# A change to a kernel

A Trainium2 kernel in raw Bass. Each change is traced through the code before it is run; then its result is given, and at the end why.

## The inputs

From the reference program:

~~~python
kernel_name = 'mk_perceiver_d1_seqx_r8_88a35f'
~~~

The reference program's inputs, by name, type and shape:

~~~text
x: float32 [16, 64, 256]
ctx_2048: float32 [16, 128, 256]
itok_BxS_0_1023: int32 [16, 64]
L0_xattn_W_kvc: float32 [256, 64]
L0_xattn_W_dq: float32 [256, 96]
L0_xattn_W_uq: float32 [96, 2048]
L0_xattn_W_qr: float32 [96, 1024]
L0_xattn_W_uk: float32 [64, 2048]
L0_xattn_W_kr: float32 [64, 64]
L0_xattn_W_uv: float32 [64, 2048]
L0_xattn_W_o: float32 [2048, 256]
L0_attn_W_qkv: float32 [768, 256]
L0_attn_b_qkv: float32 [768]
L0_attn_W_out: float32 [256, 256]
L0_attn_b_out: float32 [256]
L0_ffn_router_w: float32 [256, 64]
L0_ffn_router_bias: float32 [64]
L0_ffn_wg: float32 [64, 256, 64]
L0_ffn_wu: float32 [64, 256, 64]
L0_ffn_wd: float32 [64, 64, 256]
L0_ffn_swg: float32 [2, 256, 256]
L0_ffn_swu: float32 [2, 256, 256]
L0_ffn_swd: float32 [2, 256, 256]
~~~

## The kernel

This version passes the check below. Parts that the changes do not touch are left out, as marked.

~~~python
from contextlib import ExitStack
import concourse.bass as bass
from concourse import mybir
ALU = mybir.AluOpType
ACT = mybir.ActivationFunctionType
F32 = mybir.dt.float32
BF16 = mybir.dt.bfloat16
I32 = mybir.dt.int32
U32 = mybir.dt.uint32
AX = mybir.AxisListType
P = 128
NB, LQ, D = 16, 64, 256
LK = 128
N = NB * LQ
NT = N // P
BT = P // LQ
DC = D // P
H, HD = 16, 128
KVC, QC, R = 64, 96, 64
HALF = R // 2
LOOKBACK = 8
XSCALE = float((HD + R) ** -0.5)
HPAIR = H // 2
SD = D // H
ASCALE = float(SD ** -0.5)
NEG = -1e30
# ... lines 27 to 42 stand in the diff
            return stack.enter_context(nc.sbuf_tensor(name, shape, dt))
        def sem(name):
            return stack.enter_context(nc.semaphore(name))
        x_sb = sb("x_sb", [P, NT, D])
        ctx_sb = sb("ctx_sb", [P, BT, D])
# ... lines 48 to 53 left out
        rope_k_sb = sb("rope_k_sb", [P, 2, BT * LK])
# ... lines 55 to 60 left out
        QN = sb("QN", [P, H, KVC + R])
        QN_flat = QN[:, :, :].rearrange("p a b -> p (a b)")
        QT = sb("QT", [P, BT, H, LQ])
        QT_flat = QT[:, :, :, :].rearrange("p a b c -> p (a b c)")
        xpT = sb("xpT", [P, BT, HPAIR, P])
        xpT_flat = xpT[:, :, :, :].rearrange("p a b c -> p (a b c)")
        big = sb("big", [P, 8192 + H * HD])
# ... lines 68 to 77 left out
        ident = sb("ident", [P, P])
# ... lines 79 to 83 left out
        uvo_sb = sb("uvo_sb", [P, H // 4, 2, D])
# ... lines 85 to 89 left out
        e_iota = sb("e_iota", [P, E])
# ... lines 91 to 93 left out
        mv = sb("mv", [P, 2, 2])
        rstd = sb("rstd", [P, 2, 2])
        xn = sb("xn", [P, D])
# ... lines 97 to 100 left out
        kr_a = sb("kr_a", [P, BT * LK])
        kr_b = sb("kr_b", [P, BT * LK])
        kv_nat = sb("kv_nat", [P, BT, KVC + 1])
        rt_b = sb("rt_b", [P, H, R])
        x_max = sb("x_max", [P, BT, HPAIR])
        x_rec = sb("x_rec", [P, BT, HPAIR])
        xp = sb("xp", [P, BT, HPAIR, LK])
        ON = sb("ON", [P, BT, HPAIR, KVC])
        OT = sb("OT", [P, H // 4, 2, BT, LQ])
        held_p = sb("held_p", [P, NT])
# ... lines 111 to 115 left out
        qbd = sb("qbd", [P, BT, DC, P // SD, LQ])
# ... lines 117 to 121 left out
        aOT = sb("aOT", [P, 2, BT, LQ])
        xT = sb("xT", [P, DC, NT, P])
        logit = sb("logit", [P, NT, E])
# ... lines 125 to 131 stand in the diff
        row_s = sb("row_s", [P, 3, NT])
# ... lines 133 to 154 stand in the diff
            a_stat a_aggr a_veps a_rstd a_norm a_nT_pe a_nT a_qk_pe a_q a_k a_qbd a_v_pe a_v
# ... lines 156 to 167 stand in the diff
        segr = seg.rearrange("b q -> (b q)").rearrange("(t p) -> p t", p=P)
        setup_groups = []
        def setup_group(after, work, dst, src):
            setup_groups.append((after, work, dst, src))
            return len(setup_groups)
# ... lines 173 to 202 left out
        def interleave(steps, t_x, t_a):
            for kind, what in ORDER:
                t = t_x if kind == "x" else t_a
                if t is not None and (kind, what) in steps:
                    steps[(kind, what)](t)
        def run_tiles(eng, steps):
            interleave(steps, 0, None)
            interleave(steps, 1, 0)
# ... lines 211 to 239 stand in the diff
            sp.dma_start(w_uk_sb, w_uk).then_inc(ld_w1, 16)
            sp.dma_start(w_uv_sb, w_uv).then_inc(ld_w1, 16)
            sp.dma_start(w_o_sb, w_o.rearrange("(h p) d -> p h d", p=HD)).then_inc(ld_w1, 16)
            sp.dma_start(x_sb[:, :, :], xr).then_inc(ld_x, 16)
            sp.dma_start(rope_k_sb[KVC:P, :, :], rope_k).then_inc(ld_small, 16)
            sp.dma_start(rope_q_sb[:, :, :], rope_q).then_inc(ld_small, 16)
            sp.dma_start(bqk_sb[:, :], b_qkv[0:2 * D].rearrange("(c p) -> p c", p=P), allow_slow_non_contiguous=True).then_inc(ld_small, 16)
            sp.dma_start(bv_sb[:, :], b_qkv[2 * D:3 * D].rearrange("(o d) -> o d", o=1).to_broadcast([P, D])).then_inc(ld_small, 16)
            sp.dma_start(bout_sb[:, :], b_out.rearrange("(o d) -> o d", o=1).to_broadcast([P, D])).then_inc(ld_small, 16)
            sp.dma_start(rb_sb[:, :], router_b.rearrange("(o e) -> o e", o=1).to_broadcast([P, E])).then_inc(ld_r, 16)
            sp.dma_start(rw_sb[:, :, :], router_w.rearrange("(p c) e -> p c e", c=DC)).then_inc(ld_r, 16)
            sp.dma_start(ctx_sb[:, :, :], ctxr[0]).then_inc(ld_ctx, 16)
            with sp.Fori(1, NT) as t:
# ... lines 253 to 269 stand in the diff
            g.memset(ident[:, :], 0.0).then_inc(zeroed, 1)
            g.memset(ones_f[:, :], 1.0).then_inc(zeroed, 1)
            g.memset(pick[:, :, :, :], 0.0).then_inc(zeroed, 1)
            g.memset(causal[:, :, :], 0.0).then_inc(zeroed, 1)
            g.memset(half_neg[:, :], -0.5).then_inc(zeroed, 1)
            g.memset(kv_nat[:, :, KVC:KVC + 1], 1.0).then_inc(consts, 1)
            g.memset(v_nat[:, :, 2 * SD:2 * SD + 1], 1.0).then_inc(consts, 1)
            g.iota(key_iota[:, :], pattern=[[1, LK]], base=0, channel_multiplier=0,
# ... lines 278 to 284 stand in the diff
                g.affine_select(out=pick[:, b, :, :], in_=pick[:, b, :, :], compare_op=ALU.not_equal,
                                fill=1.0, base=-LQ * b, pattern=[[0, 2], [-1, LQ]],
                                channel_multiplier=1).then_inc(consts, 1)
            g.affine_select(out=causal[:, :, :], in_=causal[:, :, :], compare_op=ALU.is_ge,
                            fill=NEG, base=0, pattern=[[-LQ, BT], [-1, LQ]],
                            channel_multiplier=1).then_inc(consts, 1)
            g.affine_select(out=head_of[:, :], in_=ones_f[:, 0:P // SD], compare_op=ALU.is_ge,
                            fill=0.0, base=0, pattern=[[-SD, P // SD]],
                            channel_multiplier=1).then_inc(mask_step, 1)
            pool.wait_ge(mask_step, 1)
            g.affine_select(out=head_of[:, :], in_=head_of[:, :], compare_op=ALU.is_ge,
                            fill=0.0, base=SD - 1, pattern=[[SD, P // SD]],
                            channel_multiplier=-1).then_inc(consts, 1)
# ... lines 298 to 303 left out
                g.tensor_tensor(QN[:, 0:hh, KVC:], QN[:, 0:hh, KVC:], rt_b[:, 0:hh, :], ALU.add).then_inc(S["x_qn0"], 1)
# ... lines 305 to 317 left out
            def a_resb(t):
# ... lines 319 to 321 left out
                if isinstance(t, int) and t == 0:
                    pool.wait_ge(ld_small, 96)
                g.tensor_tensor(x_sb[:, t, :], x_sb[:, t, :], bout_sb[:, :], ALU.add).then_inc(S["a_resb"], 1)
            run_tiles(pool, {("x", 1): x_rstd, ("x", 8): x_qn,
                             ("a", 0): a_rstd, ("a", 2): a_qbd, ("a", 3): a_resb})
# ... lines 327 to 350 stand in the diff
            dist2 = rt_b[:, :, :].rearrange("p h r -> p (h r)").rearrange("p (t k) -> p t k", t=NT)
            v.tensor_tensor(dist, key_iota[:, :].unsqueeze(1).to_broadcast([P, NT, LK]),
                            seg_f[:, :].unsqueeze(2).to_broadcast([P, NT, LK]), ALU.subtract).then_inc(masks, 1)
            dve.wait_ge(masks, 2)
            v.tensor_scalar(dist2, dist, 0.0, NEG, ALU.is_gt, ALU.mult).then_inc(masks, 1)
            v.tensor_scalar(dist, dist, float(-LOOKBACK), NEG, ALU.is_lt, ALU.mult).then_inc(masks, 1)
            dve.wait_ge(masks, 4)
            v.tensor_tensor(neg_mask[:, :, :], dist, dist2, ALU.add).then_inc(masks, 1)
            dve.wait_ge(masks, 5)
            dve.wait_ge(ld_w2, 16 * W2_LOADS)
            v.tensor_scalar(w_kr_rot[:, 0:HALF], w_kr_sb[:, HALF:R], -1.0, None, ALU.mult).then_inc(masks, 1)
            v.tensor_copy(w_kr_rot[:, HALF:R], w_kr_sb[:, 0:HALF]).then_inc(masks, 1)
            def su_copy(dst, src):
                v.tensor_copy(dst, src).then_inc(su_ev, 1)
# ... lines 365 to 370 stand in the diff
                v.bn_stats(stats[:, k, :], x_sb[:, t, :]).then_inc(S[pre + "_stat"], 1)
                done(dve, pre + "_stat", t)
                v.memset(held[:, :], 0.0)
                v.bn_aggr(mv[:, k, :], stats[:, k, :]).then_inc(S[pre + "_aggr"], 1)
                done(dve, pre + "_aggr", t)
                v.tensor_scalar(rstd[:, k, 0:1], mv[:, k, 1:2], EPS, None, ALU.add).then_inc(S[pre + "_veps"], 1)
            def norm_apply(t, k, pre, dst, reader):
                done(dve, pre + "_rstd", t)
                done(dve, reader, t - 1)
                v.tensor_scalar(dst[:, :], x_sb[:, t, :], mv[:, k, 0:1], rstd[:, k, 1:2],
                                ALU.subtract, ALU.mult).then_inc(S[pre + "_norm"], 1)
# ... lines 382 to 384 left out
            def x_nT(t):
                done(dve, "x_nT_pe", t)
                done(dve, "x_qcT_pe", t - 1)
                v.tensor_copy(xnT[:, :, :], bank(1)[:, 0:DC * P].rearrange("p (c n) -> p c n", c=DC)).then_inc(S["x_nT"], 1)
            def x_qcT(t):
                done(dve, "x_qcT_pe", t)
                done(dve, "x_qr_pe", t - 1)
# ... lines 392 to 398 stand in the diff
                v.tensor_tensor(KK[KVC:P, :, :], kr_a[KVC:P, :].rearrange("p (b k) -> p b k", b=BT),
                                kr_b[KVC:P, :].rearrange("p (b k) -> p b k", b=BT), ALU.add).then_inc(S["x_kr"], 1)
            def x_rope(t):
                done(dve, "x_qr_pe", t)
                done(dve, "x_qt_pe3", t - 1)
                hh = H // 2
                for n, b in enumerate((4, 0)):
# ... lines 406 to 412 stand in the diff
                        last = v.tensor_tensor(rt_b[:, hs, lo:lo + HALF], src[:, :, hi:hi + HALF], sin, ALU.mult)
                    last.then_inc(S[f"x_sin{n}"], 1)
                done(dve, "x_sin1", t)
                v.tensor_tensor(QN[:, hh:, KVC:], QN[:, hh:, KVC:], rt_b[:, hh:, :], ALU.add).then_inc(S["x_qn1"], 1)
            def x_soft(t, b):
                s = ps[:, 2 * b:2 * b + 2, :].rearrange("p a (h k) -> p (a h) k", k=LK)
                done(dve, f"x_s{b}_pe", t)
                v.tensor_reduce(x_max[:, b, :], s, AX.X, ALU.max).then_inc(S[f"x_mx{b}"], 1)
# ... lines 421 to 468 left out
            def a_on(t):
# ... lines 470 to 475 left out
                for par in range(2):
                    rows = slice(LQ * par, LQ * par + LQ)
# ... lines 478 to 481 left out
            def a_res(t):
                done(dve, "a_y_pe", t)
                done(dve, "a_resb", t)
                v.tensor_tensor(x_sb[:, t, :], x_sb[:, t, :], bank(6)[:, 0:D], ALU.add).then_inc(S["a_res"], 1)
            run_tiles(dve, {
                ("x", 1): x_norm, ("x", 2): x_nT, ("a", 0): a_stats, ("x", 4): x_qcT, ("a", 0.5): a_norm, ("a", 1): a_nT,
                ("x", 6): x_kr, ("a", 3): a_v, ("x", 8): x_rope, ("a", 4): a_soft,
                ("x", 10): lambda t: x_soft(t, 0), ("x", 11): lambda t: x_soft(t, 1),
                ("x", 12): lambda t: x_ph(t, 0), ("x", 14): lambda t: x_ph(t, 1),
                ("x", 13): lambda t: x_on(t, 0), ("a", 6): a_on,
# ... lines 492 to 498 stand in the diff
            def link(ins):
                steps[0] += 1
                ins.then_inc(route, 1)
                dve.wait_ge(route, steps[0])
# ... lines 503 to 507 left out
            link(v.tensor_reduce(row_s[:, 0, :], logit[:, :, :], AX.X, ALU.max))
            link(v.tensor_tensor(logit[:, :, :], logit[:, :, :], over_e(row_s[:, 0, :]), ALU.subtract))
            for t in range(NT):
                link(v.max(top_v[:, t, :], biased[:, t, :]))
# ... lines 512 to 545 stand in the diff
            act.dma_start(seg_i[:, :], segr, allow_slow_non_contiguous=True).then_inc(ld_small, 16)
            for dst, src in (
                    (w_kvc_sb[:, :, :], w_kvc.rearrange("(c p) n -> p c n", p=P)),
# ... lines 549 to 557 left out
            def x_ctxT(t):
                done(act, "x_ctxT_pe", t)
                done(act, "x_kvT_pe", t - 1)
                s.copy(ctxT[:, :, :, :], bank(0).rearrange("p (c b k) -> p c b k", c=DC, b=BT)).then_inc(S["x_ctxT"], 1)
            def x_kvT(t):
                done(act, "x_kvT_pe", t)
                done(act, "x_s1_pe", t - 1)
                s.copy(KK[0:KVC, :, :], bank(2)[0:KVC, 0:BT * LK].rearrange("p (b k) -> p b k", b=BT)).then_inc(S["x_kvT"], 1)
            def x_kvn(t):
# ... lines 567 to 573 stand in the diff
                done(act, "x_qt_pe3", t - 1)
                s.copy(QN[:, :, 0:KVC], ps[:, 2:4, :].rearrange("p a (h c) -> p (a h) c", c=KVC)).then_inc(S["x_q"], 1)
# ... lines 576 to 625 left out
            for t in range(NT):
                done(act, "r_T_pe", t)
# ... lines 628 to 651 stand in the diff
            pe.wait_ge(sorted_out, DC)
            def tr(dst, src):
                return m.transpose(dst, src, ident[0:src.shape[0], 0:src.shape[0]])
            for n, (after, work, _, _) in enumerate(setup_groups):
                if max(after, n - 7) > 0:
                    pe.wait_ge(su_ev, max(after, n - 7))
# ... lines 658 to 681 left out
            def x_qcT(t):
# ... lines 683 to 688 left out
            def x_kr(t):
# ... lines 690 to 692 left out
            def x_kvn(t):
# ... lines 694 to 698 left out
            def x_q(t):
# ... lines 700 to 718 left out
            def x_s(t, b):
                if b == 0:
                    done(pe, "x_kr", t)
                for a in range(2):
# ... lines 723 to 725 left out
                    for h in range(4):
                        p = 4 * a + h
                        m.matmul(bank(2 * b + a)[:, h * LK:(h + 1) * LK],
                                 QT[:, b, 2 * p:2 * p + 2, :], KK[:, b, :], start=(h == 0), stop=False,
                                 skip_group_check=True)
# ... lines 731 to 785 left out
            def a_s(t):
                pe.wait_ge(S["a_qbd"], 4 * t + 4)
                done(pe, "a_k", t)
                for b in range(BT):
                    for p in range(HPAIR):
                        c, h = divmod(2 * p, P // SD)
                        m.matmul(bank(5 + b)[:, p * LQ:(p + 1) * LQ], qbd[:, b, c, h:h + 2, :],
                                 kT[:, c, b * LQ:(b + 1) * LQ], start=(p == 0), stop=False,
                                 skip_group_check=True)
# ... lines 795 to 805 left out
            def a_o(t):
# ... lines 807 to 809 left out
                for b in range(BT):
                    rows = slice(LQ * b, LQ * b + LQ)
# ... lines 812 to 833 left out
                ("x", 16): lambda t: x_ot(t, 0), ("x", 17): lambda t: x_ot(t, 1), ("y", 18): x_y})
            pe.wait_ge(ld_r, 32)
# ... lines 836 to 842 stand in the diff
                done(pe, "r_T", t)
                for c in range(DC):
                    last = m.matmul(bank(1)[:, t * E:(t + 1) * E], xT[:, c, t, :], rw_sb[:, c, :],
# ... lines 846 to 895 stand in the diff
    ang = np.arange(LK, dtype=np.float32)[:, None] * inv
    cos = np.concatenate([np.cos(ang)] * 2, axis=1).astype(np.float32)
    sin = np.concatenate([np.sin(ang)] * 2, axis=1).astype(np.float32)
    keys = np.stack([np.tile(cos.T, (1, BT)), np.tile(sin.T, (1, BT))], axis=1)
# ... lines 900 to 910 stand in the diff
    from concourse import mybir as _mybir
    from concourse.bass_utils import run_bass_kernel_spmd as _run
# ... lines 913 to 923 stand in the diff
~~~

## The check

Each version is built for the chip and then run in the instruction-level simulator with its race detector on. The run must end, and the outputs must be finite and agree with the reference within bounds. A version can fail by a data race, a semaphore race, a deadlock, NaN or inf, wrong values, a read of memory that it has not written, or a refusal by the build. The simulator fills memory that was never written with NaN and refuses most reads of bytes that still belong to an earlier tile. The race detector takes semaphore waits and drains, with what follows from them, as order. Queue order serves between TensorE's matmuls and transposes, except in the row-tile case below; on another engine it does not order a compute instruction's write after an earlier compute instruction's read, whatever the distance. It also counts as data races, when nothing orders them, two engines on one PSUM bank and 32-partition quadrant, reads included; two matmuls from different row tiles of one tiling mode into one bank and quadrant; and two Pool instructions in which different Q7 cores both read or both write the same 16 partitions, the cores being counted from each operand's start partition. A wait on an engine's compute instruction covers its earlier compute instructions. Most reads of SBUF or PSUM bytes last written under another tensor's name are refused, padding included.

## Change 1, to the kernel above

~~~diff
--- before.py
+++ after.py
@@ -27,16 +27,26 @@
 EPS = 1e-5
 E, F, TOPK = 64, 64, 4
 NSH, HS = 2, 256
-EG = 512 // F
-NG = E // EG
+CAP = P
+SLOTS = N * TOPK
+NBLK = (SLOTS + E * (CAP - 1)) // CAP
+QB = 4
+QBUF = 3
+NQ = -(-NBLK // (QB * QBUF)) * QBUF
+NBLK = NQ * QB
+WROW = 2 * DC * F + D // 2
+GB = 8
+CHOSEN_STEPS = 4 + 2 * NT + 1 + TOPK + 4
+EID_STEPS = CHOSEN_STEPS + 5 + 2 * (E.bit_length() - 1) + 5
+RANKS_AT, EID_AT = 1, 3
+LEAD = 2
 W2_LOADS = 6
-ROUTE_STEPS = 4 + 2 * NT + 1 + 2 * TOPK - 1 + 4
 ORDER = [("x", 1), ("y", 18), ("x", 2), ("a", 0), ("x", 3), ("x", 4), ("a", 0.5), ("x", 5), ("x", 6),
          ("x", 7), ("a", 1), ("x", 8), ("a", 2), ("a", 3), ("x", 9), ("a", 4), ("x", 10), ("x", 11),
          ("a", 5), ("x", 12), ("x", 12.5), ("a", 6), ("x", 13), ("x", 14), ("a", 7), ("x", 16),
          ("x", 15), ("a", 8), ("x", 17)]
 def build(nc, x, ctx, seg, w_kvc, w_dq, w_uq, w_qr, w_uk, w_kr, w_uv, w_o, w_qkv, b_qkv, w_out,
-          b_out, router_w, router_b, wg, wu, wd, swg, swu, swd, rope_k, rope_q, out):
+          b_out, router_w, router_b, w_exp, swg, swu, swd, rope_k, rope_q, out, xs, ys):
     stack = ExitStack()
     with stack:
         def sb(name, shape, dt=F32):
@@ -125,7 +135,8 @@
         biased = sb("biased", [P, NT, E])
         comb = sb("comb", [P, NT, E])
         chosen = sb("chosen", [P, NT, E])
-        is_j = sb("is_j", [P, NT, E])
+        picked = sb("picked", [P, NT, E])
+        slot_of = sb("slot_of", [P, NT, E])
         top_v = sb("top_v", [P, NT, 8])
         top_i = sb("top_i", [P, NT, 8], U32)
         top_f = sb("top_f", [P, NT, 8])
@@ -133,22 +144,49 @@
         silu = sb("silu", [P, 2, 512])
         hid = sb("hid", [P, 2, 512])
         hidT = sb("hidT", [P, 2, 512])
-        comb_g = comb[:, :, :].rearrange("p t (r e) -> p t r e", e=EG)
         GW = 512 * DC
-        gbuf = [big[:, 3 * GW * k:3 * GW * (k + 1)] for k in range(2)]
+        shared = big[:, 0:3 * GW]
+        part_iota = sb("part_iota", [P, 1])
+        tri = sb("tri", [P, P], BF16)
+        ones_b = sb("ones_b", [P, P], BF16)
+        slot_f = sb("slot_f", [P, TOPK, NT])
+        slot_u = sb("slot_u", [P, TOPK, NT], U32)
+        gate_j = sb("gate_j", [P, TOPK, NT])
+        cnt_i = sb("cnt_i", [P, 2, E], I32)
+        cnt_f = sb("cnt_f", [P, 3, E])
+        eid_col = sb("eid_col", [P, 1])
+        eid_i = sb("eid_i", [1, P], I32)
+        w_blk = big[:, 3 * GW:3 * GW + QBUF * QB * WROW].rearrange("p (k j n) -> p k j n", k=QBUF, j=QB)
+        spare = big[:, 3 * GW + QBUF * QB * WROW:]
+        sil_q = spare[:, 0:QB * F].rearrange("p (j f) -> p j f", j=QB)
+        hid_q = spare[:, 256:256 + 2 * QB * F].rearrange("p (j r f) -> p j r f", j=QB, r=2)
+        hT_q = spare[:, 768:768 + QB * P]
+        chosen_b = sb("chosen_b", [P, NT, E], BF16)
+        ZW = 2048
+        zeros = big[:, 3 * GW:3 * GW + ZW]
+        x_blk = [QT_flat[:, 1024:2048], xpT_flat[:, 0:1024], xpT_flat[:, 1024:2048]]
+        y_blk = [QN_flat[:, 0:1024], QN_flat[:, 1024:2048], QT_flat[:, 0:1024]]
+        xT_q = rt_b[:, :, :].rearrange("p h r -> p (h r)")
+        x3 = xp[:, :, :, :].rearrange("p a b c -> p (a b c)").rearrange("p (t d) -> p t d", t=NT)
+        is_all = qbd[:, :, :, :, :].rearrange("p a b c d -> p (a b c d)").rearrange(
+            "p (j t e) -> p j t e", j=TOPK, t=NT)
+        y_got = uvo_sb[:, :, :, :].rearrange("p a b c -> p (a b c)").rearrange("p (k d) -> p k d", k=GB)
         ps = stack.enter_context(nc.psum_tensor("ps", [P, 8, 512], F32))
         def bank(b):
             return ps[:, b, :]
         ld_r = sem("ld_r")
-        ld_g = [sem("ld_g0"), sem("ld_g1")]
-        route, route_ex = sem("route"), sem("route_ex")
-        ld_x, ld_ctx, ld_w1, ld_w2, ld_small, ld_ffn, ld_wd, st_out = (sem(n) for n in (
-            "ld_x", "ld_ctx", "ld_w1", "ld_w2", "ld_small", "ld_ffn", "ld_wd", "st_out"))
+        ld_shared, zero_done, scattered = (sem(n) for n in ("ld_shared", "zero_done", "scattered"))
+        route, route_ex, rank_pe, eid_pe, slots_ready, eid_ready = (sem(n) for n in (
+            "route", "route_ex", "rank_pe", "eid_pe", "slots_ready", "eid_ready"))
+        ld_q = [sem(f"ld_q{k}") for k in range(QBUF)]
+        st_y = [sem(f"st_y{k}") for k in range(QBUF)]
+        got = [sem(f"got{k}") for k in range(GB)]
+        ld_x, ld_ctx, ld_w1, ld_w2, ld_small, st_out = (sem(n) for n in (
+            "ld_x", "ld_ctx", "ld_w1", "ld_w2", "ld_small", "st_out"))
         zeroed, consts, masks, mask_step = (sem(n) for n in ("zeroed", "consts", "masks", "mask_step"))
         su_pe, su_ev, sorted_out = sem("su_pe"), sem("su_ev"), sem("sorted_out")
         names = """x_stat x_aggr x_veps x_rstd x_norm x_nT_pe x_nT x_ctxT_pe x_ctxT x_kvT_pe x_kvT
-            x_qcT_pe x_qcT x_kr_pe x_kra x_krb x_kr x_kvn_pe x_kvn x_q_pe x_q x_qr_pe x_cos0 x_cos1
-            x_sin0 x_sin1 x_qn0 x_qn1 x_qt_pe0 x_qt_pe1 x_qt_pe2 x_qt_pe3 x_qt0 x_qt1 x_qt2 x_qt3
+            x_qcT_pe x_qcT x_kr_pe x_krb x_kr x_kvn_pe x_kvn x_q_pe x_q x_qr_pe x_sin0 x_sin1 x_qn0 x_qn1 x_qt_pe0 x_qt_pe1 x_qt_pe2 x_qt_pe3 x_qt0 x_qt1 x_qt2 x_qt3
             x_s0_pe x_s1_pe x_mx0 x_mx1 x_sub0 x_sub1 x_exp0 x_exp1
             x_pl0_pe x_ph0_pe x_pl1_pe x_ph1_pe x_pl0 x_ph0 x_pl1 x_ph1
             x_o0_pe x_o1_pe x_rec0 x_rec1 x_on0 x_on1 x_ot0_pe x_ot1_pe x_ot0 x_ot1 x_y_pe x_res
@@ -156,12 +194,16 @@
             a_s_pe a_mx a_sub a_exp a_pl_pe a_ph_pe a_pl a_ph a_o_pe a_rec a_on a_ot_pe a_ot
             a_y_pe a_res a_resb
             r_stat r_aggr r_veps r_rstd r_norm r_T_pe r_T r_l_pe""".split()
-        names += ["f_gu_pe", "f_silu", "f_hid", "f_comb", "f_hT_pe", "f_hT", "f_y_pe", "f_acc"]
+        names += ["f_gu_pe", "f_silu", "f_hid", "f_hT_pe", "f_hT", "f_y_pe", "f_acc", "q_xT_pe", "q_xT",
+                  "q_up_pe", "q_silu", "q_hid", "q_hT_pe", "q_hT", "q_down_pe", "q_y", "combined"]
         S = {n: sem(n) for n in names}
         def done(eng, name, t):
             if isinstance(t, int) and t < 0:
                 return
             eng.wait_ge(S[name], t + 1)
+        ZEROS = NBLK * CAP * D // P // ZW
+        def g_not_first(g):
+            return not isinstance(g, int) or g >= QBUF
         xr = x.rearrange("b q d -> (b q) d").rearrange("(t p) d -> p t d", p=P)
         outr = out.rearrange("b q d -> (b q) d").rearrange("(t p) d -> p t d", p=P)
         ctxr = ctx.rearrange("(t b) k d -> t k b d", b=BT)
@@ -211,29 +253,27 @@
             with eng.Fori(2, NT) as t:
                 interleave(steps, t, t - 1)
             interleave(steps, None, NT - 1)
-        def gates(k):
-            b = gbuf[k]
-            return b[:, 0:GW], b[:, GW:2 * GW], b[:, 2 * GW:3 * GW].rearrange("p (n d) -> p n d", d=D)
-        def load_shared(sp):
-            gate, up, down = gates(0)
-            for dst, src in ((gate, swg), (up, swu)):
-                sp.dma_start(dst.rearrange("p (s n) -> p s n", s=NSH),
-                             src.rearrange("s (p c) h -> p s (c h)", c=DC)).then_inc(ld_g[0], 16)
-            sp.dma_start(down, swd.rearrange("s (n p) d -> p (s n) d", p=P)).then_inc(ld_g[0], 16)
-        def load_group(sp, k, r):
-            gate, up, down = gates(k)
-            for dst, src in ((gate, wg), (up, wu)):
-                src = src.rearrange("(r e) (p c) f -> r p e (c f)", e=EG, c=DC)
-                sp.dma_start(dst.rearrange("p (e n) -> p e n", e=EG), src[r]).then_inc(ld_g[k], 16)
-            src = wd.rearrange("(r n j) f d -> r (j f) n d", n=EG // 2, j=2)
-            sp.dma_start(down, src[r]).then_inc(ld_g[k], 16)
-        def run_units(eng, step):
-            for tile in range(NT):
-                step(tile, 0, tile)
-            with eng.Fori(0, NG // 2) as i:
-                for k in range(2):
-                    for tile in range(NT):
-                        step(NT * (2 * i + 1 + k) + tile, (2 * i + 1 + k, (1 + k) % 2), tile)
+        def halves(buf):
+            return buf[:, 0:GW], buf[:, GW:2 * GW], buf[:, 2 * GW:3 * GW].rearrange("p (n d) -> p n d", d=D)
+        def run_quads(eng, step):
+            for g in range(QBUF):
+                step(g, g, 0)
+            with eng.Fori(1, NQ // QBUF - 1) as i:
+                for k in range(QBUF):
+                    step(QBUF * i + k, k, i)
+            for g in range(NQ - QBUF, NQ):
+                step(g, g % QBUF, g // QBUF)
+        def shared_hidden(eng, ops, u):
+            k = u % 2
+            done(eng, "f_silu", u)
+            done(eng, "f_hT_pe", u - 2)
+            done(eng, "f_hid", u - 1)
+            ops.tensor_tensor(hid[:, k, :], silu[:, k, :], bank(2 + k), ALU.mult).then_inc(S["f_hid"], 1)
+        def shared_result(eng, ops, u):
+            done(eng, "f_y_pe", u)
+            done(eng, "f_acc", u - 1)
+            ops.tensor_tensor(x_sb[:, u, :], x_sb[:, u, :], bank(6)[:, 0:D],
+                              ALU.add).then_inc(S["f_acc"], 1)
         @block.sync
         def _(sp):
             sp.dma_start(w_uq_sb, w_uq).then_inc(ld_w1, 16)
@@ -253,17 +293,32 @@
                 done(sp, "x_ctxT_pe", t - 1)
                 sp.dma_start(ctx_sb[:, :, :], ctxr[t]).then_inc(ld_ctx, 16)
             sp.wait_ge(su_ev, len(setup_groups))
-            load_shared(sp)
-            load_group(sp, 1, 0)
-            with sp.Fori(0, NG // 2 - 1) as i:
-                for k in range(2):
-                    done(sp, "f_y_pe", NT * (2 * i + k) + NT - 1)
-                    load_group(sp, k, 2 * i + k + 1)
-            done(sp, "f_y_pe", NT * (NG - 2) + NT - 1)
-            load_group(sp, 0, NG - 1)
-            done(sp, "f_acc", NT * (NG + 1) - 1)
-            sp.dma_start(outr, x_sb[:, :, :]).then_inc(st_out, 16)
-            sp.wait_ge(st_out, 16)
+            gate, up, down = halves(shared)
+            for dst, src in ((gate, swg), (up, swu)):
+                sp.dma_start(dst.rearrange("p (s n) -> p s n", s=NSH),
+                             src.rearrange("s (p c) h -> p s (c h)", c=DC)).then_inc(ld_shared, 16)
+            sp.dma_start(down, swd.rearrange("s (n p) d -> p (s n) d", p=P)).then_inc(ld_shared, 16)
+            sp.wait_ge(su_ev, len(setup_groups) + 1)
+            xs_flat = xs.rearrange("(p r) d -> p (r d)", p=P)
+            for n in range(ZEROS):
+                sp.dma_start(xs_flat[:, n * ZW:(n + 1) * ZW], zeros).then_inc(zero_done, 16)
+            def load_quad(g, k, _):
+                if g_not_first(g):
+                    done(sp, "q_down_pe", g - QBUF)
+                for j in range(QB):
+                    e = sp.value_load(eid_i[0:1, bass.ds(QB * g + j, 1)], min_val=0, max_val=E - 1)
+                    sp.dma_start(w_blk[:, k, j, :], w_exp[bass.ds(e, 1), :, :].rearrange("o p n -> p (o n)")).then_inc(ld_q[k], 16)
+                if isinstance(g, int) and g == 0:
+                    sp.wait_ge(scattered, 16 * TOPK * NT)
+                sp.dma_start(x_blk[k].rearrange("p (j d) -> p j d", j=QB),
+                             xs.rearrange("(g j p) d -> g p j d", j=QB, p=P)[g]).then_inc(ld_q[k], 16)
+            sp.wait_ge(zero_done, 16 * ZEROS)
+            sp.wait_ge(eid_ready, 1)
+            run_quads(sp, load_quad)
+            for t in range(NT):
+                done(sp, "combined", TOPK * t + TOPK - 1)
+                sp.dma_start(outr[:, t, :], x_sb[:, t, :]).then_inc(st_out, 16)
+            sp.wait_ge(st_out, 16 * NT)
         @block.gpsimd
         def _(pool):
             g = nc.gpsimd
@@ -278,7 +333,12 @@
                    allow_small_or_imprecise_dtypes=True).then_inc(consts, 1)
             g.iota(e_iota[:, :], pattern=[[1, E]], base=0, channel_multiplier=0,
                    allow_small_or_imprecise_dtypes=True).then_inc(consts, 1)
-            pool.wait_ge(zeroed, 5)
+            g.memset(ones_b[:, :], 1.0).then_inc(zeroed, 1)
+            g.iota(part_iota[:, :], pattern=[[0, 1]], base=0, channel_multiplier=1,
+                   allow_small_or_imprecise_dtypes=True).then_inc(consts, 1)
+            pool.wait_ge(zeroed, 6)
+            g.affine_select(out=tri[:, :], in_=ones_b[:, :], compare_op=ALU.is_ge, fill=0.0,
+                            base=-1, pattern=[[1, P]], channel_multiplier=-1).then_inc(consts, 1)
             g.affine_select(out=ident[:, :], in_=ident[:, :], compare_op=ALU.not_equal, fill=1.0,
                             base=0, pattern=[[-1, P]], channel_multiplier=1).then_inc(consts, 1)
             for b in range(BT):
@@ -327,24 +387,31 @@
             for t in range(NT):
                 done(pool, "r_veps", t)
                 g.tensor_tensor(rstd[:, 0, 1:2], rstd[:, 0, 0:1], half_neg[:, :], ALU.pow).then_inc(S["r_rstd"], 1)
-            def weigh(u, group, tile):
-                done(pool, "f_hid", u)
-                if isinstance(group, int):
-                    g.memset(held_p[:, tile:tile + 1], 0.0).then_inc(S["f_comb"], 1)
-                    return
-                done(pool, "f_hT_pe", u - 2)
-                if tile == 0:
-                    pool.wait_ge(route, ROUTE_STEPS)
-                h = hid[:, tile % 2, :].rearrange("p (e f) -> p e f", e=EG)
-                r, _ = group
-                g.tensor_tensor(h, h, comb_g[:, tile, r - 1, :].unsqueeze(2).to_broadcast([P, EG, F]),
-                                ALU.mult).then_inc(S["f_comb"], 1)
-            run_units(pool, weigh)
+            pool.wait_ge(zero_done, 16 * ZEROS)
+            pool.wait_ge(slots_ready, 1)
+            for t in range(NT):
+                for j in range(TOPK):
+                    g.indirect_dma_start(
+                        out=xs, out_offset=bass.IndirectOffsetOnAxis(ap=slot_u[:, j, t:t + 1], axis=0),
+                        in_=x3[:, t, :], in_offset=None).then_inc(scattered, 16)
+            def store_quad(gq, k, _):
+                done(pool, "q_y", gq)
+                pool.dma_start(ys.rearrange("(g j p) d -> g p j d", j=QB, p=P)[gq],
+                               y_blk[k].rearrange("p (j d) -> p j d", j=QB)).then_inc(st_y[k], 16)
+            run_quads(pool, store_quad)
+            for k in range(QBUF):
+                pool.wait_ge(st_y[k], 16 * (NQ // QBUF))
+            for n in range(TOPK * NT):
+                t, j = divmod(n, TOPK)
+                done(pool, "combined", n - GB)
+                g.indirect_dma_start(
+                    out=y_got[:, n % GB, :], out_offset=None, in_=ys,
+                    in_offset=bass.IndirectOffsetOnAxis(ap=slot_u[:, j, t:t + 1], axis=0)).then_inc(got[n % GB], 16)
         @block.vector
         def _(dve):
             v = nc.vector
             dve.wait_ge(ld_small, 96)
-            dve.wait_ge(consts, 9)
+            dve.wait_ge(consts, 11)
             v.tensor_copy(seg_f[:, :], seg_i[:, :]).then_inc(masks, 1)
             dve.wait_ge(masks, 1)
             dist = xp[:, 0, :, :].rearrange("p h k -> p (h k)").rearrange("p (t k) -> p t k", t=NT)
@@ -365,6 +432,8 @@
             for n, (_, _, dst, src) in enumerate(setup_groups):
                 dve.wait_ge(su_pe, n + 1)
                 su_copy(dst, src)
+            dve.wait_ge(su_ev, len(setup_groups))
+            v.memset(zeros, 0.0).then_inc(su_ev, 1)
             def norm_stats(t, k, pre, before):
                 done(dve, before, t) if before else dve.wait_ge(ld_x, 16)
                 v.memset(held[:, :], 0.0)
@@ -392,7 +461,7 @@
                 v.tensor_copy(qcT[:, :], bank(3)[0:QC, 0:P]).then_inc(S["x_qcT"], 1)
             def x_kr(t):
                 done(dve, "x_kr_pe", t)
-                v.tensor_tensor(kr_a[KVC:P, :], bank(0)[KVC:P, 0:BT * LK], rope_k_sb[KVC:P, 0, :], ALU.mult).then_inc(S["x_kra"], 1)
+                v.tensor_tensor(kr_a[KVC:P, :], bank(0)[KVC:P, 0:BT * LK], rope_k_sb[KVC:P, 0, :], ALU.mult)
                 v.tensor_tensor(kr_b[KVC:P, :], bank(0)[KVC:P, BT * LK:2 * BT * LK], rope_k_sb[KVC:P, 1, :], ALU.mult).then_inc(S["x_krb"], 1)
                 done(dve, "x_krb", t)
                 done(dve, "x_s1_pe", t - 1)
@@ -406,7 +475,7 @@
                     src = bank(b).rearrange("p (h r) -> p h r", h=hh)
                     hs = slice(hh * n, hh * n + hh)
                     cos = rope_q_sb[:, 0, :].unsqueeze(1).to_broadcast([P, hh, R])
-                    v.tensor_tensor(QN[:, hs, KVC:], src, cos, ALU.mult).then_inc(S[f"x_cos{n}"], 1)
+                    v.tensor_tensor(QN[:, hs, KVC:], src, cos, ALU.mult)
                     done(dve, f"x_qn{n}", t - 1)
                     for lo, hi in ((0, HALF), (HALF, 0)):
                         sin = rope_q_sb[:, 1, lo:lo + HALF].unsqueeze(1).to_broadcast([P, hh, HALF])
@@ -492,7 +561,9 @@
                 ("x", 15): lambda t: x_on(t, 1), ("a", 8): a_res, ("y", 18): x_res})
             for t in range(NT):
                 norm_stats(t, 0, "r", "a_res")
-                norm_apply(t, 0, "r", xn, "r_T_pe")
+                done(dve, "r_rstd", t)
+                v.tensor_scalar(x3[:, t, :], x_sb[:, t, :], mv[:, 0, 0:1], rstd[:, 0, 1:2],
+                                ALU.subtract, ALU.mult).then_inc(S["r_norm"], 1)
             dve.wait_ge(S["r_l_pe"], NT)
             dve.wait_ge(ld_r, 32)
             steps = [0]
@@ -512,34 +583,82 @@
                 link(v.max_index(top_i[:, t, :], top_v[:, t, :], biased[:, t, :]))
             link(v.tensor_copy(top_f[:, :, :], top_i[:, :, :]))
             for j in range(TOPK):
-                dst = chosen if j == 0 else is_j
-                link(v.tensor_tensor(dst[:, :, :], e_iota[:, :].unsqueeze(1).to_broadcast([P, NT, E]),
+                link(v.tensor_tensor(is_all[:, j, :, :], e_iota[:, :].unsqueeze(1).to_broadcast([P, NT, E]),
                                      over_e(top_f[:, :, j]), ALU.is_equal))
-                if j > 0:
-                    link(v.tensor_tensor(chosen[:, :, :], chosen[:, :, :], is_j[:, :, :], ALU.add))
+            link(v.tensor_tensor(chosen[:, :, :], is_all[:, 0, :, :], is_all[:, 1, :, :], ALU.add))
+            link(v.tensor_tensor(picked[:, :, :], is_all[:, 2, :, :], is_all[:, 3, :, :], ALU.add))
+            link(v.tensor_tensor(chosen[:, :, :], chosen[:, :, :], picked[:, :, :], ALU.add))
+            link(v.tensor_copy(chosen_b[:, :, :], chosen[:, :, :]))
+            assert steps[0] == CHOSEN_STEPS, steps
+            for u in range(LEAD):
+                shared_hidden(dve, v, u)
+            dve.wait_ge(rank_pe, 1)
+            link(v.tensor_copy(cnt_i[:, 0, :], bank(5)[:, 0:E]))
+            link(v.tensor_scalar(cnt_i[:, 1, :], cnt_i[:, 0, :], CAP - 1, None, ALU.add))
+            link(v.tensor_scalar(cnt_i[:, 0, :], cnt_i[:, 1, :], CAP.bit_length() - 1, None, ALU.logical_shift_right))
+            link(v.tensor_copy(cnt_f[:, 2, :], cnt_i[:, 0, :]))
+            link(v.tensor_copy(cnt_f[:, 0, :], cnt_i[:, 0, :]))
+            src, step = 0, 1
+            while step < E:
+                dst = 1 - src
+                v.tensor_copy(cnt_f[:, dst, 0:step], cnt_f[:, src, 0:step]).then_inc(route, 1)
+                steps[0] += 1
+                link(v.tensor_tensor(cnt_f[:, dst, step:], cnt_f[:, src, step:], cnt_f[:, src, 0:E - step], ALU.add))
+                src, step = dst, 2 * step
+            ends = cnt_f[:, src, :]
+            firsts = cnt_f[:, 1 - src, :]
+            link(v.tensor_tensor(firsts, ends, cnt_f[:, 2, :], ALU.subtract))
+            link(v.tensor_scalar(cnt_f[:, 2, :], ends, part_iota[:, 0:1], None, ALU.is_le))
+            link(v.tensor_reduce(eid_col[:, :], cnt_f[:, 2, :], AX.X, ALU.add))
+            link(v.tensor_scalar(eid_col[:, :], eid_col[:, :], float(E - 1), None, ALU.min))
+            link(v.tensor_scalar(firsts, firsts, float(CAP), None, ALU.mult))
+            assert steps[0] == EID_STEPS, steps
+            link(v.tensor_tensor(slot_of[:, :, :], bank(7).rearrange("p (t e) -> p t e", t=NT),
+                                 firsts.unsqueeze(1).to_broadcast([P, NT, E]), ALU.add))
+            for j in range(TOPK):
+                link(v.tensor_tensor(picked[:, :, :], is_all[:, j, :, :], slot_of[:, :, :], ALU.mult))
+                link(v.tensor_reduce(slot_f[:, j, :], picked[:, :, :], AX.X, ALU.add))
+            v.tensor_copy(slot_u[:, :, :], slot_f[:, :, :]).then_inc(slots_ready, 1)
+            dve.wait_ge(eid_pe, 1)
+            v.tensor_copy(eid_i[:, :], bank(5)[0:1, 0:P]).then_inc(eid_ready, 1)
+            for u in range(LEAD, NT):
+                shared_hidden(dve, v, u)
+                shared_result(dve, v, u - 2)
+            shared_result(dve, v, NT - 2)
+            shared_result(dve, v, NT - 1)
             dve.wait_ge(route_ex, 1)
             link(v.tensor_tensor(comb[:, :, :], chosen[:, :, :], logit[:, :, :], ALU.mult))
             link(v.tensor_reduce(row_s[:, 1, :], comb[:, :, :], AX.X, ALU.add))
             link(v.reciprocal(row_s[:, 2, :], row_s[:, 1, :]))
             link(v.tensor_tensor(comb[:, :, :], comb[:, :, :], over_e(row_s[:, 2, :]), ALU.mult))
-            assert steps[0] == ROUTE_STEPS, steps
-            def expert(u, group, tile):
-                k = tile % 2
-                done(dve, "f_silu", u)
-                done(dve, "f_hT_pe", u - 2)
-                v.tensor_tensor(hid[:, k, :], silu[:, k, :], bank(2 + k), ALU.mult).then_inc(S["f_hid"], 1)
-                if isinstance(u, int) and u < 2:
-                    return
-                add_result(u - 2, (tile - 2) % NT)
-            def add_result(u, tile):
-                done(dve, "f_y_pe", u)
-                done(dve, "f_acc", u - 1)
-                v.tensor_tensor(x_sb[:, tile, :], x_sb[:, tile, :], bank(6 + tile % 2)[:, 0:D],
-                                ALU.add).then_inc(S["f_acc"], 1)
-            run_units(dve, expert)
-            last_u = NT * (NG + 1)
-            for u in (last_u - 2, last_u - 1):
-                add_result(u, u % NT)
+            for j in range(TOPK):
+                link(v.tensor_tensor(picked[:, :, :], is_all[:, j, :, :], comb[:, :, :], ALU.mult))
+                link(v.tensor_reduce(gate_j[:, j, :], picked[:, :, :], AX.X, ALU.add))
+            def quad(g, k, i):
+                done(dve, "q_silu", g)
+                done(dve, "q_hT_pe", g - 1)
+                up = bank(2).rearrange("p (j w f) -> p j w f", j=QB, w=2)[:, :, 1, :]
+                v.tensor_tensor(hid_q, sil_q.unsqueeze(2).to_broadcast([P, QB, 2, F]),
+                                up.unsqueeze(2).to_broadcast([P, QB, 2, F]), ALU.mult).then_inc(S["q_hid"], 1)
+                if not (isinstance(g, int) and g < 1):
+                    y_copy(g - 1, (k - 1) % QBUF, i if k else i - 1)
+                done(dve, "q_hT_pe", g)
+                done(dve, "q_down_pe", g - 1)
+                v.tensor_copy(hT_q, bank(3)).then_inc(S["q_hT"], 1)
+            def y_copy(g, k, i):
+                done(dve, "q_down_pe", g)
+                if g_not_first(g):
+                    dve.wait_ge(st_y[k], 16 * i)
+                v.tensor_copy(y_blk[k].rearrange("p (j h n) -> p h j n", j=QB, h=2),
+                              ps[:, 4:6, :].rearrange("p h (j n) -> p h j n", j=QB)).then_inc(S["q_y"], 1)
+            run_quads(dve, quad)
+            y_copy(NQ - 1, QBUF - 1, NQ // QBUF - 1)
+            for n in range(TOPK * NT):
+                t, j = divmod(n, TOPK)
+                dve.wait_ge(got[n % GB], 16 * (n // GB + 1))
+                done(dve, "combined", n - 1)
+                v.scalar_tensor_tensor(x_sb[:, t, :], y_got[:, n % GB, :], gate_j[:, j, t:t + 1], x_sb[:, t, :],
+                                       ALU.mult, ALU.add).then_inc(S["combined"], 1)
         @block.scalar
         def _(act):
             s = nc.scalar
@@ -567,7 +686,7 @@
                 done(act, "x_kvn_pe", t)
                 done(act, "x_o1_pe", t - 1)
                 if isinstance(t, int) and t == 0:
-                    act.wait_ge(consts, 9)
+                    act.wait_ge(consts, 11)
                 s.copy(kv_nat[:, :, 0:KVC], bank(1)[:, 0:BT * KVC].rearrange("p (b c) -> p b c", b=BT)).then_inc(S["x_kvn"], 1)
             def x_q(t):
                 done(act, "x_q_pe", t)
@@ -628,24 +747,34 @@
                 s.copy(xT[:, :, t, :], bank(0)[:, 0:DC * P].rearrange("p (c n) -> p c n", c=DC)).then_inc(S["r_T"], 1)
             act.wait_ge(route, 4)
             s.activation(logit[:, :, :], logit[:, :, :], ACT.Exp).then_inc(route_ex, 1)
-            def expert(u, group, tile):
-                k = tile % 2
+            def turned(u):
+                done(act, "f_hT_pe", u)
+                done(act, "f_y_pe", u - 2)
+                s.copy(hidT[:, u % 2, :], bank(4)).then_inc(S["f_hT"], 1)
+            for u in range(NT):
                 done(act, "f_gu_pe", u)
                 done(act, "f_hid", u - 2)
-                s.activation(silu[:, k, :], bank(k), ACT.Silu).then_inc(S["f_silu"], 1)
-                if isinstance(u, int) and u < 1:
-                    return
-                turn(u - 1, 1 - k)
-            def turn(u, k):
-                done(act, "f_hT_pe", u)
-                done(act, "f_y_pe", u - 2)
-                s.copy(hidT[:, k, :], bank(4 + k)).then_inc(S["f_hT"], 1)
-            run_units(act, expert)
-            turn(NT * (NG + 1) - 1, 1)
+                s.activation(silu[:, u % 2, :], bank(u % 2), ACT.Silu).then_inc(S["f_silu"], 1)
+                if u > 0:
+                    turned(u - 1)
+            turned(NT - 1)
+            def xT_copy(g):
+                done(act, "q_xT_pe", g)
+                done(act, "q_up_pe", g - 1)
+                s.copy(xT_q.rearrange("p (a n) -> p a n", a=2), ps[:, 0:2, :]).then_inc(S["q_xT"], 1)
+            def quad(g, k, i):
+                done(act, "q_up_pe", g)
+                done(act, "q_hid", g - 1)
+                gate = bank(2).rearrange("p (j w f) -> p j w f", j=QB, w=2)[:, :, 0, :]
+                s.activation(sil_q, gate, ACT.Silu).then_inc(S["q_silu"], 1)
+                if not (isinstance(g, int) and g == NQ - 1):
+                    xT_copy(g + 1)
+            xT_copy(0)
+            run_quads(act, quad)
         @block.tensor
         def _(pe):
             m = nc.tensor
-            pe.wait_ge(consts, 9)
+            pe.wait_ge(consts, 11)
             pe.wait_ge(ld_w1, 64)
             pe.wait_ge(ld_w2, 16 * W2_LOADS)
             pe.wait_ge(masks, 7)
@@ -836,7 +965,7 @@
             for t in range(NT):
                 done(pe, "r_norm", t)
                 done(pe, "r_T", t - 1)
-                odd_even = xn[:, :].rearrange("p (n c) -> p c n", c=DC)
+                odd_even = x3[:, t, :].rearrange("p (n c) -> p c n", c=DC)
                 for c in range(DC):
                     last = tr(bank(0)[:, c * P:(c + 1) * P], odd_even[:, c, :])
                 last.then_inc(S["r_T_pe"], 1)
@@ -846,50 +975,104 @@
                                     start=(c == 0), stop=(c == DC - 1))
                 last.then_inc(S["r_l_pe"], 1)
             pe.wait_ge(route, 1)
-            def up_products(u, group, tile):
-                k = tile % 2
-                buf = 0 if isinstance(group, int) else group[1]
-                if tile == 0:
-                    if isinstance(group, int):
-                        pe.wait_ge(ld_g[0], 48)
-                    else:
-                        pe.wait_ge(ld_g[buf], 24 * (group[0] - buf) + 48)
+            pe.wait_ge(ld_shared, 48)
+            def up_products(u):
+                k = u % 2
                 done(pe, "f_silu", u - 2)
                 done(pe, "f_hid", u - 2)
-                gate, up, _ = gates(buf)
+                gate, up, _ = halves(shared)
                 for w, b in ((gate, k), (up, 2 + k)):
-                    w = w.rearrange("p (s c n) -> p c s n", s=NSH if isinstance(group, int) else EG, c=DC)
+                    w = w.rearrange("p (s c n) -> p c s n", s=NSH, c=DC)
                     for c in range(DC):
-                        last = m.matmul(bank(b), xT[:, c, tile, :], w[:, c, :, :], start=(c == 0), stop=(c == DC - 1))
+                        last = m.matmul(bank(b), xT[:, c, u, :], w[:, c, :, :], start=(c == 0), stop=(c == DC - 1))
                 last.then_inc(S["f_gu_pe"], 1)
-            def down_products(u, buf, tile):
-                k = tile % 2
+            def down_products(u):
+                k = u % 2
                 done(pe, "f_hT", u)
-                done(pe, "f_acc", u - 2)
-                _, _, down = gates(buf)
+                done(pe, "f_acc", u - 1)
+                _, _, down = halves(shared)
                 for n in range(4):
-                    last = m.matmul(bank(6 + k)[:, 0:D], hidT[:, k, n * P:(n + 1) * P], down[:, n, :],
+                    last = m.matmul(bank(6)[:, 0:D], hidT[:, k, n * P:(n + 1) * P], down[:, n, :],
                                     start=(n == 0), stop=(n == 3))
                 last.then_inc(S["f_y_pe"], 1)
-            def turn_hidden(u, tile):
-                k = tile % 2
-                done(pe, "f_comb", u)
-                done(pe, "f_hT", u - 2)
+            def turn_hidden(u):
+                done(pe, "f_hid", u)
+                done(pe, "f_hT", u - 1)
                 for n in range(4):
-                    last = tr(bank(4 + k)[:, n * P:(n + 1) * P], hid[:, k, n * P:(n + 1) * P])
+                    last = tr(bank(4)[:, n * P:(n + 1) * P], hid[:, u % 2, n * P:(n + 1) * P])
                 last.then_inc(S["f_hT_pe"], 1)
-            def expert(u, group, tile):
-                up_products(u, group, tile)
-                buf = 0 if isinstance(group, int) else group[1]
-                if not (isinstance(u, int) and u < 2):
-                    down_products(u - 2, buf if tile >= 2 else 1 - buf, (tile - 2) % NT)
-                if not (isinstance(u, int) and u < 1):
-                    turn_hidden(u - 1, (tile - 1) % NT)
-            run_units(pe, expert)
-            last_u = NT * (NG + 1)
-            down_products(last_u - 2, 0, NT - 2)
-            turn_hidden(last_u - 1, NT - 1)
-            down_products(last_u - 1, 0, NT - 1)
+            def ranks():
+                pe.wait_ge(route, CHOSEN_STEPS)
+                m.matmul(bank(7), tri[:, :], chosen_b[:, :, :], start=True, stop=False, skip_group_check=True)
+                for t in range(NT - 1):
+                    later = NT - 1 - t
+                    m.matmul(bank(7)[:, (t + 1) * E:], ones_b[:, :],
+                             chosen_b[:, t, :].unsqueeze(1).to_broadcast([P, later, E]),
+                             start=False, stop=(t == NT - 2), skip_group_check=True)
+                for t in range(NT):
+                    last = m.matmul(bank(5)[:, 0:E], ones_b[:, :], chosen_b[:, t, :],
+                                    start=(t == 0), stop=(t == NT - 1))
+                last.then_inc(rank_pe, 1)
+            for u in range(NT):
+                up_products(u)
+                if u == RANKS_AT:
+                    ranks()
+                if u == EID_AT:
+                    pe.wait_ge(route, EID_STEPS)
+                    m.matmul(bank(5)[0:1, 0:P], eid_col[:, :], ident[:, :], start=True, stop=True).then_inc(eid_pe, 1)
+                if u >= 2:
+                    down_products(u - 2)
+                if u >= 1:
+                    turn_hidden(u - 1)
+            down_products(NT - 2)
+            turn_hidden(NT - 1)
+            down_products(NT - 1)
+            def turn_tokens(g, k, i):
+                pe.wait_ge(ld_q[k], 16 * (QB + 1) * (i + 1))
+                done(pe, "q_xT", g - 1)
+                for j in range(QB):
+                    tokens = x_blk[k][:, j * D:(j + 1) * D].rearrange("p (n c) -> p c n", c=DC)
+                    for c in range(DC):
+                        n = DC * j + c
+                        last = tr(bank(n // 4)[:, (n % 4) * P:(n % 4 + 1) * P], tokens[:, c, :])
+                last.then_inc(S["q_xT_pe"], 1)
+            def up_blocks(g, k):
+                done(pe, "q_xT", g)
+                done(pe, "q_hid", g - 1)
+                for j in range(QB):
+                    for c in range(DC):
+                        last = m.matmul(bank(2)[:, j * P:(j + 1) * P], xT_q[:, (DC * j + c) * P:(DC * j + c + 1) * P],
+                                        w_blk[:, k, j, c * P:(c + 1) * P], start=(c == 0), stop=(c == DC - 1))
+                last.then_inc(S["q_up_pe"], 1)
+            def down_blocks(g, k):
+                done(pe, "q_hT", g)
+                done(pe, "q_y", g - 1)
+                for j in range(QB):
+                    for h in range(2):
+                        rows = slice(F * h, F * h + F)
+                        last = m.matmul(bank(4 + h)[:, j * P:(j + 1) * P],
+                                        hT_q[rows, j * P:(j + 1) * P], w_blk[rows, k, j, 2 * DC * F:],
+                                        start=True, stop=True)
+                last.then_inc(S["q_down_pe"], 1)
+            def turn_block_hidden(g):
+                done(pe, "q_hid", g)
+                done(pe, "q_hT", g - 1)
+                for j in range(QB):
+                    last = tr(bank(3)[:, j * P:(j + 1) * P], hid_q[:, j, :, :])
+                last.then_inc(S["q_hT_pe"], 1)
+            def quad(g, k, i):
+                up_blocks(g, k)
+                if not (isinstance(g, int) and g == NQ - 1):
+                    turn_tokens(g + 1, (k + 1) % QBUF, i if k < QBUF - 1 else i + 1)
+                if not (isinstance(g, int) and g < 1):
+                    down_blocks(g - 1, (k - 1) % QBUF)
+                turn_block_hidden(g)
+            done(pe, "f_hid", NT - 1)
+            done(pe, "f_silu", NT - 1)
+            pe.wait_ge(eid_ready, 1)
+            turn_tokens(0, 0, 0)
+            run_quads(pe, quad)
+            down_blocks(NQ - 1, QBUF - 1)
 def rope_tables():
     import numpy as np
     inv = (1.0 / np.float32(10000.0) ** (np.arange(HALF, dtype=np.float32) / np.float32(HALF))).astype(np.float32)
@@ -900,11 +1083,15 @@
     signed = np.concatenate([-sin[:, :HALF], sin[:, HALF:]], axis=1)
     latents = np.stack([np.tile(cos[:LQ], (BT, 1)), np.tile(signed[:LQ], (BT, 1))], axis=1)
     return np.ascontiguousarray(keys), np.ascontiguousarray(latents)
+def expert_rows(wg, wu, wd):
+    import numpy as np
+    ins = np.concatenate([wg.reshape(E, P, DC, F), wu.reshape(E, P, DC, F)], axis=3).reshape(E, P, 2 * DC * F)
+    down = wd.reshape(E, F, 2, D // 2).transpose(0, 2, 1, 3).reshape(E, P, D // 2)
+    return np.ascontiguousarray(np.concatenate([ins, down], axis=2))
 _INS = ["x", "ctx_2048", "itok_BxS_0_1023", "L0_xattn_W_kvc", "L0_xattn_W_dq", "L0_xattn_W_uq",
         "L0_xattn_W_qr", "L0_xattn_W_uk", "L0_xattn_W_kr", "L0_xattn_W_uv", "L0_xattn_W_o",
         "L0_attn_W_qkv", "L0_attn_b_qkv", "L0_attn_W_out", "L0_attn_b_out", "L0_ffn_router_w",
-        "L0_ffn_router_bias", "L0_ffn_wg", "L0_ffn_wu", "L0_ffn_wd", "L0_ffn_swg", "L0_ffn_swu",
-        "L0_ffn_swd"]
+        "L0_ffn_router_bias", "experts", "L0_ffn_swg", "L0_ffn_swu", "L0_ffn_swd"]
 def kernel(**inputs):
     import numpy as _np
     import concourse.bacc as _bacc
@@ -913,11 +1100,14 @@
     nc = _bacc.Bacc("TRN2", target_bir_lowering=False, num_devices=1)
     arrays, args = {}, []
     tables = dict(zip(("rope_keys", "rope_latents"), rope_tables()))
-    for name in _INS + list(tables):
+    tables["experts"] = expert_rows(*(_np.asarray(inputs["L0_ffn_" + n]) for n in ("wg", "wu", "wd")))
+    for name in _INS + ["rope_keys", "rope_latents"]:
         a = _np.ascontiguousarray(inputs[name] if name in inputs else tables[name])
         arrays[f"in_{name}_dram"] = a
         args.append(nc.dram_tensor(f"in_{name}_dram", a.shape, _mybir.dt.from_np(a.dtype), kind="ExternalInput").ap())
     out = nc.dram_tensor("out_0_dram", (NB, LQ, D), _mybir.dt.float32, kind="ExternalOutput").ap()
-    build(nc, *args, out)
+    rows = [nc.dram_tensor(name, (NBLK * CAP, D), _mybir.dt.float32, kind="Internal").ap()
+            for name in ("expert_tokens", "expert_results")]
+    build(nc, *args, out, *rows)
     r = _run(nc, [arrays], core_ids=[0])
     return r.results[0]["out_0_dram"]
~~~

### Trace

1. Hunks in order.
   - Constants: CAP, NBLK, QB, QBUF, WROW, CHOSEN_STEPS, EID_STEPS.
   - Buffers: `picked`, `slot_of`, count and slot tiles, `tri`/`ones_b`/`chosen_b` in bf16, and views of `big`, QT, xpT, QN, rt_b, xp, qbd, uvo_sb.
   - Semaphores: new ones added; `x_kra`, `x_cos0`, `x_cos1` removed.
   - Helpers: `run_quads`, `shared_hidden`, `shared_result`.
   - SP: shared load, zero fill of xs, `load_quad`, output per tile.
   - Pool: three more constants, scatter, `store_quad`, gather.
   - DVE: zeros memset, x3, ranks and slots, `quad`, `y_copy`, combine.
   - ACT and PE: shared expert on banks 0-4 and 6, ranks in banks 5 and 7, quads in banks 0-5.
   - Host: `expert_rows`, two Internal DRAM tensors.

2. Constants. SLOTS = 4096; (4096 + 64·127)//128 = 95. NQ = ceil(95/12)·3 = 24, NBLK = 96. WROW = 256+128 = 384. `run_quads`: g = 0..2, then i = 1..6 gives 3..20, then 21..23 with i = 7. All 24 are covered.

3. Views. `big` has 8192+2048 = 10240 floats. Shared takes 0:3072, `w_blk` 3072:7680, spare 7680 on, ending at 8960. Zeros take 3072:5120. qbd has 2·2·8·64 = 2048 = 4·8·64; xp 2048 = 8·256; uvo_sb 4·2·256 = 2048 = 8·256; rt_b 1024. QT, QN and xpT have 2048 each, cut into disjoint halves. The views keep each tensor's name. The new own tiles add 5768 bytes; the total cannot be formed since allocations are left out.

4. Does the zeros memset hit weights still in use? It follows `dve.wait_ge(su_ev, len(setup_groups))`, and the old kernel already overwrote 3072:6144 at that point. `w_blk` and spare are written only after `eid_ready`, or later in the chain. SP waits for `len+1` before reading zeros, and for `16 * ZEROS` (12 DMAs, 12·2048 = 24576 = 96·256) before loading `w_blk`.

5. Constants counter: the old nine are two ones columns, two iotas, ident, two picks, causal, head_of. `part_iota` and `tri` make 11. `zeroed` reaches 6 with `ones_b`, and the wait is 6. `tri` keeps i - p - 1 >= 0, so it counts earlier tokens strictly.

6. Removed increments. `kr_a` has no increment now, but `done(dve, "x_krb", t)` waits on the next DVE instruction, which covers it. The cosine products precede the sine ones; `x_sin0`/`x_sin1` cover them. Whether the left-out Pool line names `x_cos0` is not visible.

7. Router norm. The wait on `r_T_pe` is gone; each t writes its own `x3[:, t, :]`. Can `bn_aggr` of t+1 overwrite mv while the norm of t reads it? `done(dve, "r_stat", t+1)` sits before it and covers the earlier norm. Pool's new rstd needs `r_veps` of t+1, which is later still. `x_y_pe` of the last tile is waited on in `x_res` before xp is reused.

8. Step counts. 4 + 16 + 1 + 4 + 4 = 29, as in CHOSEN_STEPS. Then 5, six doublings of 2, and 5 more give 51 = EID_STEPS. After six flips `src` is 0, so ends are row 0 and firsts row 1. In each doubling the unlinked copy and the add write disjoint columns, and the link waits for both.

9. Ranks. `ones_b` over all t puts counts on every partition of bank 5. Bank 7 gets `tri` with start, then later tiles without start: 7 adds, one column range each. 0/1 values in bf16 with fp32 sums are exact. Slot = rank + 128·first block. The index of block p is the number of ends <= p, clipped to 63. Bank 5 is rewritten by the id matmul only after route 51, hence after the count copy; PE's quads wait on `eid_ready` before bank 5 is used again. Counts + 127, shifted by 7, give ceil(n/128) in int32.

10. Shared expert and deadlock. PE u=1 waits for route 29, reached before DVE's `shared_hidden(0)`. DVE does hid 0 and 1, then waits `rank_pe`. PE u=2: `down_products(0)` needs `f_hT` 0, given by ACT at u=1. PE u=3 waits for route 51, which needs only `rank_pe`. Then down(1) needs `f_acc` 0: DVE makes it after hid(2), which needs `f_silu` 2 and `f_hT_pe` 0. Both are already possible. Middle trip u=5: up needs hid 3, down(3) needs acc 2, issued after hid(4), which needs turn(2). At the end DVE adds NT-2 and NT-1. No cycle appears.

11. Bank sharing there: bank k goes to ACT, 2+k to DVE, 4 to ACT, 6 to DVE. PE returns to each after `f_silu`/`f_hid` u-2, `f_hT` u-1, `f_acc` u-1. Before quad 0 PE waits for `f_hid` and `f_silu` of 7.

12. Quads. PE order at g: up(g), tokens(g+1), down(g-1), hidden(g). ACT: silu(g), xT_copy(g+1). DVE: hid(g), y_copy(g-1), hT(g). At g=0, up needs `q_xT` 0, and PE issued tokens(0) first. At g=1, down(0) needs hT 0, then y_copy(0) proceeds, then hT(1) after turn(1). Bank 2 is read by ACT, then by DVE after `q_silu`; PE rewrites it after `q_hid` g-1. Banks 0-1 wait `q_xT` g-1, bank 3 `q_hT` g-1, banks 4-5 `q_y` g-1. The two K=64 row tiles write banks 4 and 5 separately, so no row-tile collision arises; per the Trainium skill's PSUM page only the same bank and quadrant collides.

13. DMA counts. `ld_q[k]` gains 80 per round; g=2 asks for tokens(3, 0, 1), 160; g=22 asks 640 on slot 2. A reload waits `q_down_pe` g-3, after PE's wait and all its reads. `y_copy` at i=1, k=0 handles g=2 with wait 0; k=1 handles g=3 with wait 16, which is the store of g=0; the last waits 112. Pool's final wait is 128 = 16·8. Each `got` slot is refilled only after `combined` n-8.

14. DRAM order. Zero fill, then Pool's wait, then 32 scatters, then SP's wait for 512 before quad 0's tokens; later quads follow on SP's queue. Could two unordered scatters hit the same row? Each (token, expert) has its own rank within its expert, so slots are unique; the skill's DMA page asks for unique indices in one DMA, and they are. Gathers follow all stores. Whether the detector resolves indirect rows exactly is not shown.

15. Layout. Gate and up follow (p c) order like `tokens`' c n split; down rows 64h+f match the duplicated `hid_q` transpose. Padding rows are zero and yield zero. Gates are the normalised comb by j, added by `scalar_tensor_tensor` with `combined` n-1 waited.

16. Weighing. No fault is established in the printed lines. The riskiest new access is the overlapping indirect scatter into xs; unique slots close its overlap, and `pool.wait_ge(zero_done, 16 * ZEROS)` with SP's `scattered` wait closes its two ends. Remaining doubt lies in dynamic loads and left-out lines. The forecast is a pass.

Verdict before the run: it passes the check (chance of passing: 80 in 100).

### Result

The version passed the check.

## Why change 1 passed

A near version failed with a data race:

~~~text
PsumBankConflict: PSUM bank conflict (core 0): PE WRITE(ps) and the earlier PE WRITE(ps) both use PSUM bank 4, partitions 0-31, and nothing orders them: the earlier instruction is PE instruction #1566 and engine PE is only synchronized with PE instructions through #1549. PSUM collision: two Tensor Engine matmuls from different row tiles (stationary operands at SBUF partitions 0 and 64, tiling mode 64x128) write the same PSUM bank quadrant (partitions 0-127 and 0-127) without ordering. The PE array runs different row tiles of one tiling mode concurrently; on trn2 this is NRT error 1004 (PSUM_COLLISION) at 4 or more fp32 columns per matmul and silently wrong sums at 1-2 columns.
[cut]
~~~

From that version to this one:

~~~diff
--- before.py
+++ after.py
@@ -650,5 +650,6 @@
                 if g_not_first(g):
                     dve.wait_ge(st_y[k], 16 * i)
-                v.tensor_copy(y_blk[k].rearrange("p (a n) -> p a n", a=2), ps[:, 4:6, :]).then_inc(S["q_y"], 1)
+                v.tensor_copy(y_blk[k].rearrange("p (j h n) -> p h j n", j=QB, h=2),
+                              ps[:, 4:6, :].rearrange("p h (j n) -> p h j n", j=QB)).then_inc(S["q_y"], 1)
             run_quads(dve, quad)
             y_copy(NQ - 1, QBUF - 1, NQ // QBUF - 1)
@@ -1050,6 +1051,5 @@
                     for h in range(2):
                         rows = slice(F * h, F * h + F)
-                        n = 2 * j + h
-                        last = m.matmul(bank(4 + n // 4)[:, (n % 4) * P:(n % 4 + 1) * P],
+                        last = m.matmul(bank(4 + h)[:, j * P:(j + 1) * P],
                                         hT_q[rows, j * P:(j + 1) * P], w_blk[rows, k, j, 2 * DC * F:],
                                         start=True, stop=True)
~~~

The easiest place to break was `down_blocks`. The two operands sliced by `rows` have 64 partitions starting at 0 or 64, so h=0 and h=1 use different row tiles. Queue order does not order those against each other. `bank(4 + h)[:, j * P:(j + 1) * P]` gives tile 0 only bank 4 and tile 64 only bank 5, for all four j. Between quads, `done(pe, "q_y", g - 1)` waits for the copy that follows `q_down_pe`.

The near version used `bank(4 + n // 4)` with n = 2j + h. Then j=0 put n=0 and n=1 in bank 4, one from each row tile; j=2 did the same in bank 5. Its message names this kind of pair: bank 4, stationary operands at partitions 0 and 64, mode 64x128, PE instruction #1566 with synchronisation only through #1549. The rule is in the task's check, in the message and on the skill's PSUM page, which reports error 1004 or wrong sums for it.

The copy must match the new placement. `"p (j h n) -> p h j n"` puts bank h, block j at output columns 128h to 128h+127 of row group j. This agrees with `expert_rows`, which stores down half h on partitions 64h to 64h+63.

On a chip. No chip run of this version is shown, and a pass in the simulator leaves that open.

The trace in hindsight. Step 12 decided it: "two K=64 row tiles write banks 4 and 5 separately". One statement is too narrow. Step 10 says route 51 "needs only `rank_pe`"; the DVE queue first passes `shared_hidden` 0 and 1, so `f_silu` 0 and 1 are needed too. PE issued their products before the wait for 51, so there is still no cycle. The other counts hold on recount: 95, 24, 96, 5768 bytes, 29, 51, 512, 160, 640, 112, 128. Step 7 rested on the unprinted body of `x_res`; step 6 left Pool's use of `x_cos0` open. The pass settles for the checker that open name, the fit in SBUF and the dynamic loads. It does not settle the doubt of step 14: no race was reported on the indirect rows, but whether the detector resolves them exactly is still not shown.

To carry over. When matmuls contract over 64-partition slices starting at 0 and 64, list the PSUM bank and quadrant of each row tile; unordered writes from both, in one tiling mode, into one bank and quadrant collide, even at disjoint columns. If the bank mapping changes, recheck the evacuating copy's layout.
